# A change to a kernel

A Trainium2 kernel in raw Bass. Each change is traced through the code before it is run; then its result is given, and at the end why.

## The inputs

The reference program's inputs, by name, type and shape:

~~~text
x: float32 [12500, 64]
src: int32 [412500]
dst: int32 [412500]
edge_weight1: float32 [412500, 1]
L0_gnn_W1: float32 [64, 64]
L0_gnn_b1: float32 [64]
L0_gnn_W2: float32 [64, 64]
L0_gnn_b2: float32 [64]
L1_gnn_eW1: float32 [129, 128]
L1_gnn_eb1: float32 [128]
L1_gnn_eW2: float32 [128, 128]
L1_gnn_eb2: float32 [128]
L1_gnn_nW1: float32 [192, 128]
L1_gnn_nb1: float32 [128]
L1_gnn_nW2: float32 [128, 64]
L1_gnn_nb2: float32 [64]
~~~

## The kernel

This version passes the check below. Parts that the changes do not touch are left out, as marked.

~~~python
import concourse.bass as bass
from concourse import mybir
from contextlib import ExitStack
N_NODES = 12500
N_EDGES = 412500
P = 128
NB = 100
ROWS = NB * P
TI = 3224
LAST = N_EDGES - 127 * TI
PAD = 98 * P
EP = TI * P
ND = 99
NBK = 98
F = 64
HID = 128
NCH = 49
TC = 70
CAP = TC * P
GT = 5
AT = 2
NGR = TC // GT
KEYS = 102
NU = 50
PIECE = 7
NPC = 7
NSLOT = 4
# ... lines 28 to 34 stand in the diff
    fp32 = mybir.dt.float32
    bf16 = mybir.dt.bfloat16
    i32 = mybir.dt.int32
    fp8 = mybir.dt.float8e4
    ALU = mybir.AluOpType
    ACT = mybir.ActivationFunctionType
    AX = mybir.AxisListType.X
    DS = bass.ds
    root = ExitStack()
    with root:
        def sem(name):
            return root.enter_context(nc.semaphore(name))
        s_mark = sem("s_mark")
        def wait_here(e, s, v):
            e.wait_ge(s, v)
            e.sem_inc(s_mark, 1)
        def past(e, s, v):
            if not isinstance(v, int) or v > 0:
                e.wait_ge(s, v)
        def sbt(ctx, name, shape, dt):
            return ctx.enter_context(nc.sbuf_tensor(name, shape, dt))
        def pst(ctx, name, dt=fp32, n=None):
# ... lines 57 to 208 left out
        with st:
# ... lines 210 to 224 left out
            with nc.Block() as block:
# ... lines 226 to 229 left out
                def _(e):
# ... lines 231 to 239 left out
                    for n, t in enumerate((kk, vv)):
# ... lines 241 to 331 left out
        with tz:
# ... lines 333 to 361 left out
            with p1:
                RB = [sbt(p1, f"RB{n}", [P, 2, PIECE, 512], fp8) for n in range(NSLOT)]
                gs = sbt(p1, "rows_of", [P, NU], fp32)
                mg = sbt(p1, "mg", [P, NU], fp32)
# ... lines 366 to 384 left out
                cb = [sbt(p1, f"cb{n}", [P, KEYS], bf16) for n in range(2)]
                mx = sbt(p1, "mx", [P, KEYS], bf16)
                SBk = sbt(p1, "SBk", [P, 2 * KEYS], fp32)
                Ui = sbt(p1, "Ui", [P, P], bf16)
                last = sbt(p1, "last", [P, P], bf16)
                zero = sbt(p1, "zero", [P, 2 * W3], bf16)
                scc = sbt(p1, "scc", [P, 2], fp32)
                DG = sbt(p1, "DG", [P, 2, P], bf16)
                TD = sbt(p1, "TD", [P, 2 * W3], bf16)
                raw = sbt(p1, "raw", [P, 2, W3], fp32)
                et = sbt(p1, "et", [P, 2, F], fp32)
                eq = sbt(p1, "eq", [P, 2], fp32)
                E3 = sbt(p1, "E3", [P, 2, W3], bf16)
                R = [pst(p1, f"R1{n}") for n in range(2)]
                S = pst(p1, "S1")
                HP = pst(p1, "HP1")
                PS = [pst(p1, f"PS{n}", n=1024) for n in range(2)]
                c_init, v_key, v_oh, v_rk, v_lh, v_sb, v_ld = (sem(f"c_{n}") for n in ("init", "key", "oh", "rk", "lh", "sb", "ld"))
                v_un, v_dg, v_ep, v_mx, v_gs, p_r, p_s, p_u, p_h = (sem(f"c_{n}") for n in ("un", "dg", "ep", "mx", "gs", "pr", "ps", "pu", "ph"))
                a_c, a_u, a_h, d_ld = (sem(f"c_{n}") for n in ("ac", "au", "ah", "dld"))
                a_of, a_w, v_f, p_tr, v_sa, d_bk, a_lh, v_lb = (sem(f"c_{n}") for n in ("aof", "aw", "vf", "ptr", "vsa", "dbk", "alh", "vlb"))
                NVF = 8
                NAW = 3
                nm = 2 * NCH + 4
                TR = 260
# ... lines 410 to 415 stand in the diff
                        e.memset(Ui[:, :], 1.0).then_inc(c_init, 1)
                        e.memset(last[:, :], 0.0).then_inc(c_init, 1)
                        e.memset(zero[:, :], 0.0)
                        e.wait_ge(c_init, 2)
                        e.affine_select(out=Ui[:, :], in_=Ui[:, :], compare_op=ALU.is_ge, fill=0.0, base=0,
                                        pattern=[[1, P]], channel_multiplier=-1)
                        e.affine_select(out=last[:, :], in_=last[:, :], compare_op=ALU.not_equal, fill=1.0, base=-(P - 1),
                                        pattern=[[0, P]], channel_multiplier=1).then_inc(c_init, 1)
                        def onehots(i, g):
                            if isinstance(i, int):
                                e.wait_ge(v_key, i * 2 + 3)
                                past(e, p_s, i * NGR + (g + 1 - NGR))
                            else:
                                wait_here(e, v_key, i * 2 + 3)
                                wait_here(e, p_s, i * NGR + (g + 1 - NGR))
                            for k in range(GT):
                                ins = e.tensor_scalar(OH[:, g * GT + k, :], iot1[:, 0:KEYS], kd[:, g * GT + k:g * GT + k + 1], None, ALU.is_equal)
                            ins.then_inc(v_oh, 1)
                        for g in range(NGR):
                            onehots(0, g)
                        with e.Fori(1, NCH) as i:
                            for g in range(NGR):
# ... lines 438 to 441 left out
                    def _(e):
# ... lines 443 to 447 left out
                        def turn(i, rank, unit):
                            if rank:
                                e.wait_ge(v_ld, i + 1)
                                load(i + 1)
                            if unit:
                                c = i - 1
                                rows(c)
                                for n in range(NPC):
                                    b = RB[n % NSLOT]
                                    e.wait_ge(a_u, c * NU + (1 + PIECE * (n + 1)))
                                    e.dma_start(adj[n][DS(c, 1), :, :].rearrange("a p w -> p (a w)"),
                                                b[:, 0, :, :].rearrange("p u w -> p (u w)").bitcast(bf16)).then_inc(d_st[n % NSLOT], 16)
                                    for h in range(2):
                                        e.dma_start(adjT[h][n * PIECE:(n + 1) * PIECE, :, DS(c, 1), :].rearrange("u p a w -> p u (a w)"),
                                                    b[halves[h], 1, :, :].bitcast(bf16)).then_inc(d_st[n % NSLOT], 16)
# ... lines 463 to 470 left out
                        turn(0, True, False)
                        turn(1, True, True)
                        with e.Fori(2, NCH) as i:
                            turn(i, True, True)
                        turn(NCH, False, True)
# ... lines 476 to 480 left out
                    def _(e):
                        def ranks(i, g):
                            v = i * NGR + g
                            b = R[g % 2]
                            e.wait_ge(v_oh, v + 1)
                            past(e, v_rk, v - 1)
                            past(e, a_c, v if g else v - 1)
                            w = OH[:, g * GT:(g + 1) * GT, :]
                            e.matmul(b[:, 0:GT * KEYS], lhsT=Ui[:, :], rhs=w.rearrange("p t k -> p (t k)"), start=True, stop=True)
                            if g:
                                e.matmul(b[:, 0:GT * KEYS], lhsT=last[:, :], rhs=cb[(g - 1) % 2][:, :].unsqueeze(1).to_broadcast([P, GT, KEYS]),
                                         start=False, stop=True, skip_group_check=True)
                            for k in range(GT - 1):
                                m = GT - 1 - k
                                ins = e.matmul(b[:, (k + 1) * KEYS:GT * KEYS], lhsT=ones[:, :], rhs=w[:, k:k + 1, :].to_broadcast([P, m, KEYS]),
                                               start=False, stop=True, skip_group_check=True)
                            ins.then_inc(p_r, 1)
                        def buckets(i, g):
                            e.wait_ge(v_lh, i * NGR + (g + 1))
                            e.wait_ge(a_of, i * NGR + (g + 1))
                            e.wait_ge(a_lh, i * NGR + (g + 1))
                            if g == 0:
                                past(e, v_sb, i)
                            for k in range(GT):
                                ins = e.matmul(S[0:KEYS, 0:2 * P], lhsT=OHf[g % 2][:, k, :], rhs=LH[g % 2][:, k, :],
                                               start=g == 0 and k == 0, stop=g == NGR - 1 and k == GT - 1)
                            ins.then_inc(p_s, 1)
# ... lines 508 to 512 left out
                        def counts(i, u):
                            v = (i - 1) * NU + u
# ... lines 515 to 530 left out
                        def sums(i, u):
                            if u > 1:
                                wait_here(e, a_u, i * NU + (u + 1))
                            else:
                                e.wait_ge(a_u, i * NU + (u + 1))
                                past(e, a_h, i)
                                e.matmul(HP[:, 0:2 * W3], lhsT=ones[:, :], rhs=zero[:, :], start=True, stop=True)
                            n, k = divmod(u - 1, PIECE)
                            for x_ in range(2):
                                for h in range(2):
                                    at = x_ * 256 + h * P
                                    ins = e.matmul(HP[:, h * W3:(h + 1) * W3], lhsT=RB[n % NSLOT][:, 0, k, at:at + P],
                                                   rhs=T3a[:, 2 * (u - 1) + x_, :], start=False, stop=True, skip_group_check=True)
                            ins.then_inc(p_h, 1)
                        def selves(i):
                            e.wait_ge(v_dg, i + 1)
                            for h in range(2):
                                ins = e.matmul(HP[:, h * W3:(h + 1) * W3], lhsT=DG[:, h, :], rhs=TD[:, h * W3:(h + 1) * W3],
                                               start=False, stop=True, skip_group_check=True)
                            ins.then_inc(p_h, 1)
                        def step(i, u, before):
                            counts(i, u)
                            if u == 0 and before:
                                sums(i - 2, 47)
                                sums(i - 2, 48)
                            if u == 1 and before:
                                sums(i - 2, 49)
# ... lines 558 to 588 stand in the diff
                    @block.scalar
                    def _(e):
                        def count(i, g):
                            v = i * NGR + g
                            e.wait_ge(p_r, v + 1)
                            e.activation(cb[g % 2][:, :], R[g % 2][:, (GT - 1) * KEYS:GT * KEYS], ACT.Copy).then_inc(a_c, 1)
                        def widen(i, g):
                            e.wait_ge(v_oh, i * NGR + (g + 1))
                            past(e, p_s, i * NGR + (g - 1))
                            e.activation(OHf[g % 2][:, :, :], OH[:, g * GT:(g + 1) * GT, :], ACT.Copy).then_inc(a_of, 1)
                        def scaled(i, g):
                            e.wait_ge(v_lb, i * NGR + (g + 1))
                            past(e, p_s, i * NGR + (g - 1))
                            for k in range(AT):
                                t = g * GT + k
                                for c in range(2):
                                    ins = e.activation(LH[g % 2][:, k, c * P:(c + 1) * P], LB[g % 2][:, k, :], ACT.Copy, scale=pl[:, c, t:t + 1])
                            ins.then_inc(a_lh, 1)
                        def record(c):
                            e.wait_ge(v_f, c * NVF + 1)
# ... lines 609 to 614 stand in the diff
                            c = i - 1
                            e.wait_ge(p_u, c * NU + (u + 1))
                            if u == 0:
                                past(e, v_dg, c)
                                e.activation(scc[:, :], PS[0][:, 0:2], ACT.Copy).then_inc(a_u, 1)
                                return
                            n, k = divmod(u - 1, PIECE)
                            if u == 1:
                                past(e, v_gs, c * 2)
                            if u == NU // 2:
                                past(e, v_gs, c * 2 + 1)
                            if k == 0:
                                past(e, d_st[n % NSLOT], uses(n, c) * 48)
                                if n >= NSLOT:
                                    e.wait_ge(p_h, c * NU + PIECE * (n - NSLOT + 1))
                                else:
                                    past(e, p_h, c * NU - NU + PIECE * (n + NSLOT + 1 if n < 3 else n + 1))
                            e.sem_inc(s_mark, 1)
                            e.activation(RB[n % NSLOT][:, :, k, :], PS[u % 2][:, :].rearrange("p (a w) -> p a w", a=2), ACT.Copy,
                                         accum_out=gs[:, u:u + 1], saturate=False).then_inc(a_u, 1)
                        def result(c):
# ... lines 636 to 667 stand in the diff
                        e.memset(ddc[:, :], 0.0).then_inc(v_key, 1)
                        e.memset(mx[:, :], 0.0).then_inc(v_mx, 1)
                        e.sem_inc(v_key, 1)
                        e.memset(mg[:, :], 0.0).then_inc(v_gs, 1)
                        e.memset(E3[:, :, 3 * F:W3], 1.0)
                        def keys(i):
                            e.wait_ge(d_ld, i * 16 + 16)
                            e.wait_ge(v_key, i * 2 + 2)
                            past(e, v_oh, i * NGR)
                            e.tensor_scalar(kd[:, :], ld[:, 0, :], ddc[:, 0:1], None, ALU.subtract).then_inc(v_key, 1)
                            e.wait_ge(v_key, i * 2 + 3)
                            e.tensor_scalar(ddc[:, :], ddc[:, :], 128.0, None, ALU.add).then_inc(v_key, 1)
                        def payload(i):
                            past(e, v_lh, i * NGR)
                            past(e, a_lh, i * NGR)
                            e.tensor_copy(pl[:, :, :], ld[:, 1:3, :]).then_inc(v_ld, 1)
# ... lines 684 to 689 stand in the diff
                                ins = e.tensor_tensor_reduce(out=rj[:, k, :], in0=R[g % 2][:, k * KEYS:(k + 1) * KEYS], in1=OH[:, t, :],
                                                             scale=1.0, scalar=0.0, op0=ALU.mult, op1=ALU.add, accum_out=rk[:, t:t + 1])
                            ins.then_inc(v_rk, 1)
                        def places(i, g):
                            e.wait_ge(v_rk, i * NGR + (g + 1))
                            past(e, p_s, i * NGR + (g - 1))
                            past(e, a_lh, i * NGR + (g - 1))
                            for k in range(AT):
                                t = g * GT + k
                                ins = e.tensor_scalar(LB[g % 2][:, k, :], iot1[:, 0:P], rk[:, t:t + 1], None, ALU.is_equal)
                            ins.then_inc(v_lb, 1)
                            for k in range(AT, GT):
                                t = g * GT + k
                                for c in range(2):
                                    ins = e.tensor_scalar(LH[g % 2][:, k, c * P:(c + 1) * P], iot1[:, 0:P], rk[:, t:t + 1], pl[:, c, t:t + 1],
                                                          ALU.is_equal, ALU.mult)
                            ins.then_inc(v_lh, 1)
                        def filled(i):
                            K = KEYS
                            e.wait_ge(p_s, i * NGR + NGR)
                            past(e, v_f, i * NVF)
                            past(e, d_bk, i * 64)
                            past(e, p_tr, i)
                            e.tensor_copy(vi[0:K, :], S[0:K, 0:P]).then_inc(v_f, 1)
                            e.wait_ge(v_f, i * NVF + 1)
                            e.tensor_scalar(sli[0:K, :], vi[0:K, :], 8, None, ALU.arith_shift_right).then_inc(v_f, 1)
                            e.tensor_scalar(dli[0:K, :], vi[0:K, :], 255, None, ALU.bitwise_and).then_inc(v_f, 1)
                            e.wait_ge(v_f, i * NVF + 3)
                            e.tensor_copy(sdf[0:K, 0, :], sli[0:K, :]).then_inc(v_f, 1)
                            e.scalar_tensor_tensor(sdf[0:K, 1, :], sli[0:K, :], 1.0, dli[0:K, :], ALU.min, ALU.add).then_inc(v_f, 1)
                        def sorted_(i):
                            e.wait_ge(p_tr, i + 1)
                            past(e, v_un, i * NU)
                            past(e, v_sa, i)
                            e.tensor_copy(SBk[:, :], S[:, TR:TR + 2 * KEYS]).then_inc(v_sb, 1)
                            e.wait_ge(v_sb, i + 1)
                            e.tensor_copy(SBall[:, DS(i * KEYS, KEYS)], SBk[:, 0:KEYS]).then_inc(v_sa, 1)
                        def parts(i):
                            e.wait_ge(a_w, i * NAW + 2)
                            e.tensor_tensor(wr[0:KEYS, :], wf[0:KEYS, :], w3[0:KEYS, 0, :], ALU.subtract).then_inc(v_f, 1)
                            e.wait_ge(v_f, i * NVF + 6)
# ... lines 731 to 740 stand in the diff
                            o = OU[u % 5]
                            if u == 0:
                                flat = o[:, :, :].rearrange("p x w -> p (x w)")
                                for q in range(4):
                                    b = KEYS + BLK + q
                                    ins = e.tensor_scalar(flat[:, q * P:(q + 1) * P], iot1[:, q // 2 * P:(q // 2 + 1) * P], SBk[:, b:b + 1], None,
                                                          ALU.is_equal)
                            else:
                                for x_ in range(2):
                                    b = 2 * (u - 1) + x_
                                    e.tensor_scalar(o[:, x_, 0:P], iot1[:, 0:P], SBk[:, b:b + 1], None, ALU.is_equal)
                                    ins = e.tensor_scalar(o[:, x_, P:3 * P], iot1[:, :], SBk[:, KEYS + b:KEYS + b + 1], None, ALU.is_equal)
                            ins.then_inc(v_un, 1)
                        def diagonal(i):
                            c = i - 1
                            e.wait_ge(a_u, c * NU + 1)
                            past(e, p_h, c * NU)
                            for h in range(2):
                                e.tensor_scalar(DG[:, h, :], idb[:, :], scc[:, h:h + 1], None, ALU.mult)
                            e.tensor_copy(selfc[:, DS(c * 2, 2)], scc[:, :])
                            e.tensor_copy(TD[:, :], T3af[:, DS(c * (2 * W3), 2 * W3)]).then_inc(v_dg, 1)
                        def finish(c, n):
# ... lines 763 to 767 left out
                            elif n == 1:
                                ins = e.tensor_tensor(et[:, :, :], et[:, :, :], raw[:, :, 2 * F:3 * F], ALU.add)
                            elif n == 2:
                                ins = e.tensor_scalar(eq[:, :], raw[:, :, 3 * F], 1.0, None, ALU.max)
                            elif n == 3:
                                ins = e.reciprocal(eq[:, :], eq[:, :])
                            elif n == 4:
                                ins = e.tensor_tensor(et[:, :, :], et[:, :, :], eq[:, :].unsqueeze(2).to_broadcast([P, 2, F]), ALU.mult)
                            elif n == 5:
                                ins = e.tensor_copy(E3[:, :, 0:F], et[:, :, :])
                            elif n == 6:
                                ins = e.tensor_tensor(et[:, :, :], et[:, :, :], E3[:, :, 0:F], ALU.subtract)
                            elif n == 7:
                                ins = e.tensor_copy(E3[:, :, F:2 * F], et[:, :, :])
                            elif n == 8:
                                ins = e.tensor_tensor(et[:, :, :], et[:, :, :], E3[:, :, F:2 * F], ALU.subtract)
                            elif n == 9:
                                ins = e.tensor_copy(E3[:, :, 2 * F:3 * F], et[:, :, :])
                            elif n == 10:
                                ins = e.tensor_copy(T3bf[:, DS(c * (2 * W3), 2 * W3)], E3[:, :, :].rearrange("p h w -> p (h w)"))
                            else:
                                ins = e.tensor_copy(cinv["d"][:, DS(c * 2, 2)], eq[:, :])
                            ins.then_inc(v_ep, 1)
                        def counted(c, h):
                            a, b = (1, NU // 2) if h == 0 else (NU // 2, NU)
                            e.wait_ge(a_u, c * NU + b)
                            e.wait_ge(v_gs, c * 2 + (h + 1))
                            e.tensor_tensor(mg[:, a:b], mg[:, a:b], gs[:, a:b], ALU.max).then_inc(v_gs, 1)
                        def step(i, u, before):
                            unit(i, u)
                            if u == 30:
                                counted(i - 1, 0)
                            if u == 5 and before:
                                counted(i - 2, 1)
                            if before and 6 <= u < 6 + EPI:
# ... lines 803 to 841 stand in the diff
                        e.wait_ge(v_ep, NCH * EPI)
                        counted(NCH - 1, 1)
                        e.wait_ge(v_gs, 2 * NCH + 1)
                        e.tensor_reduce(eq[:, 0:1], mx[:, :], AX, ALU.max).then_inc(v_key, 1)
                        e.tensor_reduce(eq[:, 1:2], mg[:, 1:NU], AX, ALU.max).then_inc(v_key, 1)
                        e.wait_ge(v_key, nm + 2)
                        e.tensor_scalar(eq[:, 0:1], eq[:, 0:1], P + 0.5, None, ALU.is_ge).then_inc(v_key, 1)
                        e.tensor_scalar(eq[:, 1:2], eq[:, 1:2], MOST, None, ALU.is_ge).then_inc(v_key, 1)
                        e.wait_ge(v_key, nm + 4)
                        e.tensor_tensor(flag[:, :], flag[:, :], eq[:, 0:1], ALU.add).then_inc(v_key, 1)
                        e.wait_ge(v_key, nm + 5)
                        e.tensor_tensor(flag[:, :], flag[:, :], eq[:, 1:2], ALU.add).then_inc(v_key, 1)
            fv = ExitStack()
            with fv:
                pv = pst(fv, "pv")
                with nc.Block() as block:
                    @block.tensor
                    def _(e):
                        e.wait_ge(v_key, nm + 6)
                        e.matmul(pv[:, 0:1], lhsT=onef[:, :], rhs=flag[:, :], start=True, stop=True).then_inc(c_init, 1)
                    @block.vector
# ... lines 863 to 868 left out
            with hx:
# ... lines 870 to 885 left out
                def dense(name, mat, tin, k, count, parts):
# ... lines 887 to 892 left out
                    with cx:
                        ps = [pst(cx, f"hp{name}{n}") for n in range(2)]
                        with nc.Block() as block:
                            @block.sync
                            def _(e):
                                def turn(i):
                                    for n in range(NPC):
                                        past(e, h_p, i * NPC + (b_p + n + 1 - NPC))
                                        for part, v in mat(i, n):
                                            e.dma_start(RG[part, n, :].bitcast(bf16), v).then_inc(h_l[n], 16)
                                turn(0)
                                with e.Fori(1, NCH) as i:
                                    turn(i)
                            @block.tensor
                            def _(e):
                                def turn(i, b):
                                    e.wait_ge(h_e, i + (b_g + 1))
                                    e.matmul(ps[b][:, 0:2 * W], lhsT=ones[:, :], rhs=zero[:, 0:2 * W], start=True, stop=True)
                                    for n in range(NPC):
                                        wait_here(e, h_l[n], i * 32 + (b_l + 32))
                                        for k_ in range(2 * PIECE):
                                            for h in range(2):
                                                ins = e.matmul(ps[b][:, h * W:(h + 1) * W], lhsT=RG[:, n, k_ * 256 + h * P:k_ * 256 + (h + 1) * P],
                                                               rhs=tin3[:, n * 2 * PIECE + k_, 0:W], start=False, stop=True, skip_group_check=True)
                                        ins.then_inc(h_p, 1)
                                    e.wait_ge(h_d, i + (b_g + 1))
                                    for h in range(2):
                                        ins = e.matmul(ps[b][:, h * W:(h + 1) * W], lhsT=DG[b][:, h, :], rhs=TD[b][:, h * W3:h * W3 + W],
                                                       start=False, stop=True, skip_group_check=True)
                                    ins.then_inc(h_g, 1)
                                e.wait_ge(h_v, 2)
                                with e.Fori(0, NCH // 2) as j:
                                    turn(j * 2, 0)
                                    turn(j * 2 + 1, 1)
                                turn(NCH - 1, 0)
                            @block.vector
                            def _(e):
# ... lines 930 to 971 left out
                                def turn(i, b):
                                    nonlocal seen
                                    seen = 0
                                    diagonal(i, b)
                                    finish(i, 1 - b)
                                with e.Fori(0, NCH // 2) as j:
                                    turn(j * 2 + 1, 1)
                                    turn(j * 2 + 2, 0)
# ... lines 980 to 1033 left out
        with gx:
# ... lines 1035 to 1062 left out
            with nc.Block() as block:
# ... lines 1064 to 1120 left out
                def _(e):
                    with e.If(taken(e)):
# ... lines 1123 to 1127 left out
                        for n in range(4):
                            if n == 0:
                                e.dma_start(gs[:, :], src[0:16].rearrange("(a n) -> a n", a=1)).then_inc(q_w[7], 16)
                            with e.Fori(0, G8) as j:
# ... lines 1132 to 1148 left out
                def _(e):
                    with e.If(taken(e)):
# ... lines 1151 to 1155 left out
                        for n in range(4):
                            with e.Fori(0, G8) as j:
# ... lines 1158 to 1173 left out
                def _(e):
                    with e.If(taken(e)):
# ... lines 1176 to 1192 left out
                        for n, (fr, to) in enumerate(HOPS):
                            with e.Fori(0, G8) as j:
# ... lines 1195 to 1321 left out
        def skewed(e, slots, ngl, turns):
            depth = max(n for slot in slots for n, _ in slot)
            def turn(i, first, last):
                for g in range(depth if last else ngl):
                    for slot in slots:
                        steps = [f(i, g - n) for n, f in slot if (g >= n or not first) and (g < n or not last)]
                        while steps:
                            steps = [x for x in steps if next(x, None)]
            turn(0, True, False)
            with e.Fori(1, turns) as i:
                turn(i, False, False)
            turn(turns, False, True)
# ... lines 1334 to 1340 left out
        with cx:
# ... lines 1342 to 1377 left out
            with nc.Block() as block:
                @block.sync
                def _(e):
# ... lines 1381 to 1383 left out
                    def turn(i, begun):
# ... lines 1385 to 1409 left out
                    with e.If(fits(e)):
                        turn(0, False)
                        with e.Fori(1, FTURNS) as i:
                            turn(i, True)
# ... lines 1414 to 1482 left out
                def _(e):
                    with e.If(fits(e)):
# ... lines 1485 to 1502 left out
                        def places(i, g):
                            q = block_of(g)
                            n = SIZE[g % GB9]
                            if g % GB9 == 0:
                                done(e, l_ob, i, g - GB9 - 1)
                                b = i * 2 + (q if g >= 0 else q - 2)
                                e.tensor_copy(sk[q][:, 0:NCH], SBr[:, DS(b * NCH, NCH)])
                                e.tensor_copy(sk[q][:, NCH:NCH + 2], SBall[:, DS((i if g >= 0 else i - 1) * KEYS + (BLK + 2 * q), 2)]).then_inc(l_sk, 1)
                                e.wait_ge(l_sk, b + 1)
                            done(e, l_a, i, g - 2)
                            t = first(g)
                            e.tensor_tensor(Os[g % 2][:, 0:n, :], sk[q][:, t:t + n].unsqueeze(2).to_broadcast([P, n, P]),
                                            iof1[:, :].unsqueeze(1).to_broadcast([P, n, P]), ALU.is_equal).then_inc(l_ob, 1)
                            yield True
# ... lines 1517 to 1532 left out
                        skewed(e, [[(0, onehot)], [(2, bias2)], [(2, places)], [(4, finish)]], NGF, FTURNS)
        ex.close()
        cx = ExitStack()
        with cx:
# ... lines 1537 to 1566 left out
            with nc.Block() as block:
# ... lines 1568 to 1581 left out
                def _(e):
                    with e.If(spills(e)):
# ... lines 1584 to 1587 left out
                        with e.Fori(0, TI // M8) as j:
# ... lines 1589 to 1598 left out
                def _(e):
                    with e.If(spills(e)):
# ... lines 1601 to 1603 left out
                        with e.Fori(0, TI // M8) as j:
# ... lines 1605 to 1615 left out
                def _(e):
                    with e.If(spills(e)):
# ... lines 1618 to 1620 left out
                        with e.Fori(0, TI // M8) as j:
# ... lines 1622 to 1628 left out
                def _(e):
                    with e.If(spills(e)):
# ... lines 1631 to 1637 left out
                        with e.Fori(0, TI // M8) as j:
                            for m in range(M8):
# ... lines 1640 to 1648 left out
                                for n, (a, b) in enumerate(((xQ3[:, 0:HID], xQ3[:, HID:2 * HID]), (xQ[:, :], xQ3[:, 2 * HID:3 * HID]),
# ... lines 1650 to 1763 left out
~~~

## The check

Each version is built for the chip and then run in the instruction-level simulator with its race detector on. The run must end, and the outputs must be finite and agree with the reference within bounds. A version can fail by a data race, a semaphore race, a deadlock, NaN or inf, wrong values, a read of memory that it has not written, or a refusal by the build. The simulator fills memory that was never written with NaN and refuses most reads of bytes that still belong to an earlier tile.

## Change 1, to the kernel above

~~~diff
--- before.py
+++ after.py
@@ -28,7 +28,8 @@
 PW = PIECE * 512
 BLK = 98
 W3 = 3 * F + 1
-UNITS = [list(range(NU * g // NGR, NU * (g + 1) // NGR)) for g in range(NGR)]
+LATE = [list(range(NU - 8, NU - 4)), list(range(NU - 4, NU))]
+UNITS = [list(range((NU - 8) * g // (NGR - 2), (NU - 8) * (g + 1) // (NGR - 2))) for g in range(NGR - 2)]
 EPI = 12
 MOST = 16.5
 def gnn_kernel(nc, x, src, dst, ew, W1, b1, W2, b2, eW1, eb1, eW2, eb2, nW1, nb1, nW2, nb2, out):
@@ -410,6 +411,10 @@
                 d_st = [sem(f"c_dst{n}") for n in range(NSLOT)]
                 def uses(n, c):
                     return c * 2 + n // NSLOT if n % NSLOT < 3 else c * 1
+                def units(i, g, now, tail):
+                    if g < 2:
+                        return i - 1, (LATE[g] if tail else [])
+                    return i, (UNITS[g - 2] if now else [])
                 with nc.Block() as block:
                     @block.gpsimd
                     def _(e):
@@ -558,31 +563,35 @@
                                 selves(i - 2)
                             if u >= 4:
                                 sums(i - 1, u - 3)
-                        def turn(i, rank, unit, before):
+                        def turn(i, rank, unit, tail, before):
                             for g in range(NGR):
-                                us = UNITS[g] if unit else []
+                                k, us = units(i, g, unit, tail)
                                 if rank:
                                     if g + 1 < NGR:
                                         ranks(i, g + 1)
                                     else:
                                         ranks(i + 1, 0)
+                                for u in us[:2]:
+                                    step(k, u, before)
                                 if unit and g == 0:
+                                    buckets(i - 1, NGR - 1)
+                                if unit and g == 1:
                                     turned(i - 1)
-                                for u in us[:2]:
-                                    step(i, u, before)
-                                if rank and g:
+                                if rank and g >= 2:
                                     buckets(i, g - 1)
-                                if rank and g == NGR - 1:
-                                    buckets(i, g)
                                 for u in us[2:]:
-                                    step(i, u, before)
+                                    step(k, u, before)
+                                if rank and g == 1:
+                                    buckets(i, 0)
                         e.wait_ge(c_init, 3)
                         ranks(0, 0)
-                        turn(0, True, False, False)
-                        turn(1, True, True, False)
-                        with e.Fori(2, NCH) as i:
-                            turn(i, True, True, True)
-                        turn(NCH, False, True, True)
+                        turn(0, True, False, False, False)
+                        turn(1, True, True, False, False)
+                        with e.Fori(1, NCH // 2) as j:
+                            turn(j * 2, True, True, True, True)
+                            turn(j * 2 + 1, True, True, True, True)
+                        turn(NCH, False, True, True, True)
+                        turn(NCH + 1, False, False, True, True)
                         for u in (47, 48, 49):
                             sums(NCH - 1, u)
                         selves(NCH - 1)
@@ -609,6 +618,7 @@
                             past(e, d_bk, c * 64)
                             e.activation(w3[0:KEYS, 0, :], S[0:KEYS, P:2 * P], ACT.Copy).then_inc(a_w, 1)
                             e.activation(wf[0:KEYS, :], S[0:KEYS, P:2 * P], ACT.Copy).then_inc(a_w, 1)
+                        def targets(c):
                             e.wait_ge(v_f, c * NVF + 5)
                             e.activation(sdr[0:KEYS, :, :], sdf[0:KEYS, :, :], ACT.Copy).then_inc(a_w, 1)
                         def keep(i, u):
@@ -636,32 +646,35 @@
                             e.wait_ge(p_h, c * NU + NU)
                             past(e, v_ep, c * EPI)
                             e.activation(raw[:, :, :].rearrange("p h w -> p (h w)"), HP[:, 0:2 * W3], ACT.Copy).then_inc(a_h, 1)
-                        def turn(i, rank, unit, before):
+                        def turn(i, rank, unit, tail, before):
                             for g in range(NGR):
-                                if unit and g == 0:
-                                    record(i - 1)
+                                k, us = units(i, g, unit, tail)
                                 if rank:
-                                    widen(i, g)
                                     if g + 1 < NGR:
                                         count(i, g + 1)
                                     else:
                                         count(i + 1, 0)
-                                us = UNITS[g] if unit else []
-                                early = 2 if g == NGR - 1 else len(us)
-                                for u in us[:early]:
-                                    keep(i, u)
-                                    if u == 3 and before:
-                                        result(i - 2)
+                                    widen(i, g)
+                                if unit and g == 1:
+                                    targets(i - 1)
+                                for n, u in enumerate(us):
+                                    if unit and g == 0 and n == 2:
+                                        record(i - 1)
+                                    keep(k, u)
+                                    if u == 1 and before:
+                                        result(k - 2)
+                                if unit and g == 0 and not us:
+                                    record(i - 1)
                                 if rank:
                                     scaled(i, g)
-                                for u in us[early:]:
-                                    keep(i, u)
                         count(0, 0)
-                        turn(0, True, False, False)
-                        turn(1, True, True, False)
-                        with e.Fori(2, NCH) as i:
-                            turn(i, True, True, True)
-                        turn(NCH, False, True, True)
+                        turn(0, True, False, False, False)
+                        turn(1, True, True, False, False)
+                        with e.Fori(1, NCH // 2) as j:
+                            turn(j * 2, True, True, True, True)
+                            turn(j * 2 + 1, True, True, True, True)
+                        turn(NCH, False, True, True, True)
+                        turn(NCH + 1, False, False, True, True)
                         result(NCH - 1)
                     @block.vector
                     def _(e):
@@ -684,6 +697,9 @@
                             e.wait_ge(v_ld, i + 1)
                         def ranks(i, g):
                             e.wait_ge(a_c, i * NGR + (g + 1))
+                            if g == NGR - 1:
+                                e.wait_ge(v_mx, i + 1)
+                                e.tensor_tensor(mx[:, :], mx[:, :], cb[g % 2][:, :], ALU.max).then_inc(v_mx, 1)
                             past(e, v_rk, i * NGR + g)
                             for k in range(GT):
                                 t = g * GT + k
@@ -731,10 +747,6 @@
                             e.tensor_copy(w3[0:KEYS, 1, :], wr[0:KEYS, :]).then_inc(v_f, 1)
                             e.wait_ge(v_f, i * NVF + 7)
                             e.tensor_tensor(w3[0:KEYS, 2, :], wr[0:KEYS, :], w3[0:KEYS, 1, :], ALU.subtract).then_inc(v_f, 1)
-                        def fullest(i):
-                            e.wait_ge(a_c, i * NGR + NGR)
-                            e.wait_ge(v_mx, i + 1)
-                            e.tensor_tensor(mx[:, :], mx[:, :], cb[(NGR - 1) % 2][:, :], ALU.max).then_inc(v_mx, 1)
                         def unit(i, u):
                             v = (i - 1) * NU + u
                             past(e, p_u, v - 4)
@@ -803,39 +815,37 @@
                                 finish(i - 2, u - 6)
                             if u == 25:
                                 diagonal(i)
-                        def turn(i, rank, unit_, before):
+                        def turn(i, rank, unit_, tail, before):
                             for g in range(NGR):
-                                us = UNITS[g] if unit_ else []
+                                k, us = units(i, g, unit_, tail)
+                                if rank and g == NGR - 4:
+                                    keys(i + 1)
+                                for u in us[:2]:
+                                    step(k, u, before)
+                                if rank:
+                                    ranks(i, g)
+                                for u in us[2:3]:
+                                    step(k, u, before)
+                                if unit_ and g == 1:
+                                    sorted_(i - 1)
                                 if rank:
                                     if g == 0:
                                         payload(i)
-                                    elif g == NGR - 4:
-                                        keys(i + 1)
+                                    places(i, g)
                                 if unit_ and g == 0:
-                                    if rank:
-                                        ranks(i, g)
-                                    sorted_(i - 1)
-                                for u in us[:2]:
-                                    step(i, u, before)
-                                if rank and not (unit_ and g == 0):
-                                    ranks(i, g)
-                                for u in us[2:3]:
-                                    step(i, u, before)
-                                if rank:
-                                    places(i, g)
-                                if unit_ and g == 1:
+                                    filled(i - 1)
+                                if unit_ and g == 2:
                                     parts(i - 1)
                                 for u in us[3:]:
-                                    step(i, u, before)
-                            if rank:
-                                fullest(i)
-                                filled(i)
+                                    step(k, u, before)
                         keys(0)
-                        turn(0, True, False, False)
-                        turn(1, True, True, False)
-                        with e.Fori(2, NCH) as i:
-                            turn(i, True, True, True)
-                        turn(NCH, False, True, True)
+                        turn(0, True, False, False, False)
+                        turn(1, True, True, False, False)
+                        with e.Fori(1, NCH // 2) as j:
+                            turn(j * 2, True, True, True, True)
+                            turn(j * 2 + 1, True, True, True, True)
+                        turn(NCH, False, True, True, True)
+                        turn(NCH + 1, False, False, True, True)
                         for n in range(EPI):
                             finish(NCH - 1, n)
                         e.wait_ge(v_mx, NCH + 1)
~~~

### Trace

1. The diff, hunk by hunk.
- Constants: `LATE` is new, and `UNITS` now splits 42 units over 12 groups.
- Block head: `units(i, g, now, tail)` returns `(i - 1, LATE[g])` for g < 2 and `(i, UNITS[g - 2])` otherwise.
- Tensor `turn`: units go through `step(k, u, before)`. `buckets(i - 1, NGR - 1)` moves to g 0 of the next turn, `turned(i - 1)` to g 1, and `buckets(i, 0)` to the end of g 1. It touches `S`, `R`, `HP`, `PS`, `p_s`, `p_u`. The loop becomes `Fori(1, NCH // 2)` with two turns per trip, and `turn(NCH + 1, ...)` is added.
- Scalar: `targets(c)` is split from `record(c)` (`w3`, `wf`, `sdr`, `a_w`). `count` goes before `widen`, `result(k - 2)` moves to u 1, and the loop form is the same as on tensor.
- Vector: `fullest` is folded into `ranks` at g 13 (`mx`, `cb[1]`, `v_mx`). `sorted_(i - 1)` moves to g 1 between `us[2:3]` and `us[3:]` (`SBk`, `v_sb`, `v_sa`, `v_un`). `filled(i - 1)` moves to g 0 and `parts` to g 2. The loop form is the same.

2. The unit lists. NU = 50 and NGR = 14, so `LATE[0]` = 42..45 and `LATE[1]` = 46..49. `UNITS[0]` = 0..2, `UNITS[1]` = 3..6, and so on to `UNITS[11]` = 38..41. All 50 are present once. Units 42..49 of unit-turn k run in turn k + 1.

3. The folded `mx` read. `ranks(i, 13)` reads `cb[13 % 2]` = `cb[1]` after `a_c >= i * 14 + 14`. The next writer is `count(i + 1, 1)`, which waits `p_r >= (i + 1) * 14 + 2`. Tensor's `ranks(i + 1, 1)` waits `past(e, v_rk, v - 1)`, with v - 1 = (i + 1) * 14. That value comes from the last instruction of vector's `ranks(i, 13)`, behind the `mx` operation on a strict FIFO engine. The wait on `v_mx >= i + 1` matches one increment at init plus one per chunk. The overwrite is ordered.

4. Turn 0. Tensor now issues buckets up to g 12 only: `buckets(0, 0)` at g 1, then `buckets(0, 1)` at g 2, up to `buckets(0, 12)` at g 13. At g 2, places on vector wait `past(e, p_s, 1)`. That increment comes from `buckets(0, 0)` at tensor's g 1, whose inputs are the g 0 outputs of vector and scalar. Progress continues.

5. Turn 1. Tensor g 0: `ranks(1, 1)` needs `v_rk >= 14` and `a_c >= 15`. The first is supplied at the end of turn 0 and the second by `count(1, 0)`, the last count of scalar's turn 0. Then `buckets(0, 13)` waits for `v_lh`, `a_of` and `a_lh` >= 14, all from turn 0, and makes `p_s` 14. Vector g 0: `ranks(1, 0)`, `payload(1)`, `places(1, 0)` (`p_s >= 13`), then `filled(0)` with `p_s >= 14`. Scalar's `record(0)` waits `v_f >= 1`, and `targets(0)` at g 1 waits `v_f >= 5`, which `filled(0)` provides. Vector g 1: `us` is empty because tail is False. `sorted_(0)` waits `p_tr >= 1`, and its `past(e, v_un, 0)` is no wait. The body of `turned` is left out, but its order after `targets` inputs is reachable. Then `UNITS` 0..41 of k = 1 run at g 2..13, so `v_un` = 42 at the end of turn 1.

6. Turn 2 on vector, the first trip of the loop, i = 2, tail True. Is `v_un` enough for the moved `sorted_`?
- g 0: k = 1, us = 42..45. All four are issued: `us[:2]`, `us[2:3]`, `us[3:]`. `v_un` can reach 46.
- g 1: k = 1, us = 46, 47, 48, 49. `us[:2]` issues 46 and 47, and `us[2:3]` issues 48. `v_un` can reach 49.
- Next in program order is `sorted_(i - 1)` = `sorted_(1)`, whose line `past(e, v_un, i * NU)` waits for `v_un >= 50`.
- Unit 49 stands in `for u in us[3:]: step(k, u, before)`, after `sorted_` on the same queue.

`unit` ends in `ins.then_inc(v_un, 1)`, once per unit. The printed initial memsets on vector do not touch `v_un`. The old code called `sorted_(1)` after all 50 units of turn 1, so its count was exactly 50. Now the vector engine waits for its own later increment.

7. Could another engine raise `v_un`? The printed increments of `v_un` are in vector's `unit` only. It is a count of built one-hots that guards the `SBk` overwrite: `unit(1, 49)` still reads `SBk` columns 96, 97 and their partners, which `sorted_(1)` would replace. The wait is therefore meaningful, and it holds vector for ever. Tensor follows: `buckets(2, 0)` has `past(e, v_sb, 2)`, which needs `sorted_(1)`. Scalar's `scaled(2, 1)` waits `v_lb` from places, also behind the stuck wait.

8. The loop bounds, a second place. `Fori(0, NCH // 2)` in `dense` runs turns 0..47 and is followed by `turn(NCH - 1, 0)`, so the end is exclusive. Here `Fori(1, 24)` gives j = 1..23, turns 2..47. Then comes `turn(49, ...)`, and turn 48 is never run on tensor, scalar or vector. `turn(49)` would take k = 48, u = 42: vector waits `past(e, p_u, v - 4)` with v = 47 * 50 + 42 = 2392, so 2388. Units through (47, 41) give only 46 * 50 + 42 = 2342. Tensor's `sums(47, 39)` waits `a_u >= 2390`, equally out of reach. This too is a hang, but much later.

9. Any race before turn 2, g 1? `filled(0)` and `record(0)` both read bank `S`, and `record` waits `v_f >= 1`, the increment on vector's only read there. `buckets(1, 0)` comes after `turned(0)` and waits `past(e, v_sb, 1)`, set by `sorted_(0)`'s read of `S`. In turn 2, `buckets(1, 13)` writes `S` before `filled(1)`, which waits `p_s >= 28`. `LH` and `LB` reuse is guarded by `p_s` and `a_lh` at distance two groups. Nothing unordered is seen on the printed lines. New operands are the same buffers on the same engines, so the build has nothing new to refuse there.

10. Weighing. The self-wait at `sorted_(1)` in turn 2 holds on every schedule and is met first. The missing turn 48 would hang independently. Both lead to a stop in which instructions wait for ever. The forecast is a deadlock, with `v_un` at 49 against a wait for 50.

Verdict before the run: it deadlocks (chance of passing: 2 in 100).

### Result

The version deadlocked.

~~~text
DeadlockException: Deadlock detected!
simulate(): machine quiescent with 5 timeline(s) still parked — deadlock:
  Core 0: DVE waits for an instruction of its own.
  The program has branches, so an instruction said to be still to come may never run.
  Core 0: DVE is stuck at I-7394 (EventSemaphore, just before kernel.py:740): c_un (Sem123) is 49 and must be >= 50. DVE I-7283 (TensorScalarPtr, kernel.py:764) adds 1 on each pass of its loop, and DVE is stuck in that loop at I-7394; 189 more instructions would add to it.
  Core 0: PE is stuck at I-1988 (EventSemaphore, just before kernel.py:531): c_un (Sem123) is 49 and must be >= 50. DVE I-7283 (TensorScalarPtr, kernel.py:764) adds 1 on each pass of its loop, and DVE is stuck in that loop at I-7394; 189 more instructions would add to it.
  Core 0: PL is stuck at I-374 (EventSemaphore, just before kernel.py:437): c_key (Sem117) is 8 and must be >= 9. DVE I-7889 (TensorScalarPtr, kernel.py:690) would add 1, but comes 370 instructions after I-7394, where DVE is stuck; 9 more instructions would add to it.
  Core 0: ACT is stuck at I-5386 (EventSemaphore, just before kernel.py:643): c_pu (Sem130) is 49 and must be >= 50. PE I-1841 (Matmult, kernel.py:533) adds 1 on each pass of its loop, and PE is stuck in that loop at I-1988; 157 more instructions would add to it.
  Core 0: SP is stuck at I-596 (DMACopy, kernel.py:463): c_au (Sem133) is 49 and must be >= 50. ACT I-5313 (Activation, kernel.py:643) adds 1 on each pass of its loop, and ACT is stuck in that loop at I-5386; 157 more instructions would add to it.
~~~

## Trying a fix

Step 6 found it: DVE stuck before line 740 is `sorted_(1)`, `c_un` at 49 against 50, with unit 49 queued behind. Put `sorted_` after `us[3:]`, where `SBk` is fully read. Step 8's skipped turn 48 needs its own call on tensor, scalar and vector.

~~~diff
--- before.py
+++ after.py
@@ -591,4 +591,5 @@
                             turn(j * 2, True, True, True, True)
                             turn(j * 2 + 1, True, True, True, True)
+                        turn(NCH - 1, True, True, True, True)
                         turn(NCH, False, True, True, True)
                         turn(NCH + 1, False, False, True, True)
@@ -674,4 +675,5 @@
                             turn(j * 2, True, True, True, True)
                             turn(j * 2 + 1, True, True, True, True)
+                        turn(NCH - 1, True, True, True, True)
                         turn(NCH, False, True, True, True)
                         turn(NCH + 1, False, False, True, True)
@@ -827,6 +829,4 @@
                                 for u in us[2:3]:
                                     step(k, u, before)
-                                if unit_ and g == 1:
-                                    sorted_(i - 1)
                                 if rank:
                                     if g == 0:
@@ -839,4 +839,6 @@
                                 for u in us[3:]:
                                     step(k, u, before)
+                                if unit_ and g == 1:
+                                    sorted_(i - 1)
                         keys(0)
                         turn(0, True, False, False, False)
@@ -845,4 +847,5 @@
                             turn(j * 2, True, True, True, True)
                             turn(j * 2 + 1, True, True, True, True)
+                        turn(NCH - 1, True, True, True, True)
                         turn(NCH, False, True, True, True)
                         turn(NCH + 1, False, False, True, True)
~~~

In turn 2 unit 49 now raises `v_un` to 50 before `sorted_(1)` waits, and unit 49 needs only tensor counts already issued. `buckets(2, 0)` stands after units 48 and 49 on tensor, so no cycle forms. Turn 48 restores `p_s`, `v_mx` and the unit counts. The open risk is a wait or an order in the left-out bodies of `turned`, `counts` or `rows` that the moved calls break; the printed counts all close. Chance of passing: 83 in 100.

The patched version passed the check.

The pass confirms the patched order and the added turn 48 together; neither was tested alone, and the patched version was not run on a chip. It cures both faults: no wait is loosened. It gives up the change's placing of `sorted_(i - 1)` ahead of `places(i, 1)` and the last late unit, and keeps the rest. The forecast's doubt about `turned`, `counts` and `rows` rested on left-out lines. No other printed place needs mending.

## Why change 1 failed

An engine cannot get past a wait when the increment it still lacks stands behind that wait on its own queue and nothing else can supply it. The rule comes from the program order in the code and from the Trainium skill's page on PSUM, which gives VectorE's queue as strict FIFO. Before the change, all units of the previous turn stood ahead of `sorted_`. After it, unit 49 of chunk 0 stands behind `sorted_(1)`, so the wait for 50 is met with 49. A chip would hang too, since no other engine supplies the increment.

The trace in hindsight. The verdict before the run was right, and step 6 decided it.

Step 7 parks tensor at the wrong place: "`buckets(2, 0)` has `past(e, v_sb, 2)`". PE stopped earlier, at `counts(1, 49)`, whose step precedes `buckets(2, 0)`. ACT likewise stopped in `keep(1, 49)`, before `scaled(2, 1)`. Step 9's "vector's only read there" is too wide: `sorted_` also reads `S`.

Step 5's account of `turned` rested on left-out lines. Step 8's missing turn 48 recounts correctly, but the failing run stopped before it could show. The patched version runs that turn through `turn(NCH - 1, True, True, True, True)`, so its pass does not show what the omission alone would do.

To carry over. When deferred work moves into the next turn of a software pipeline, count the producer's increments up to each same-engine wait, slice by slice, and check that the new loop bounds still cover every turn when two turns go into one trip.
